# Four transformer layers with attention and mixture-of-experts updates on one residual

A Trainium2 kernel in raw Bass, and a series of changes to it. Each change is traced through the code, then its result is given.

The residual `x` stays in SBUF as 16 blocks of 128 tokens by 256 features, and eight stages update it in turn before `store` writes it out. Each step of a stage opens an `nc.Block()` with one instruction stream for each engine it uses, and most streams loop over the 16 blocks with `Fori`. GpSimd stages a block in `xs`, TensorE transposes it and does the matmuls into fixed PSUM banks, ScalarE copies and applies functions, and VectorE folds the result into `x`. Within a block, counting semaphores order the engines, with wait values computed from the loop index; between steps, the end of the `nc.Block()` does. `route` picks experts per token into `comb`, and `experts` runs all of them in a two-buffer pipeline, scaling each output by its column of `comb`.

## The inputs

The reference program's inputs, by name, type and shape:

~~~text
x: float32 [16, 128, 256]
ctx_2048: float32 [16, 128, 256]
mask_BxS2_bk0: bool [16, 128]
g_xattn: float32 [4]
g_ffn: float32 [4]
L0_xattn_decay: float32 []
L0_xattn_W_in: float32 [256, 256]
L0_xattn_b_in: float32 [256]
L0_xattn_W_out: float32 [256, 256]
L0_xattn_b_out: float32 [256]
L0_xattn_gamma: float32 [256]
L0_xattn_beta: float32 [256]
L0_ffn_weight: float32 [256, 256]
L0_ffn_scale_weight: float32 [256]
L0_ffn_bias: float32 [256]
L1_ffn_router_w: float32 [16, 256]
L1_ffn_w_gate: float32 [16, 256, 176]
L1_ffn_w_up: float32 [16, 256, 176]
L1_ffn_w_down: float32 [16, 176, 256]
L1_ffn_sh_gate: float32 [256, 704]
L1_ffn_sh_up: float32 [256, 704]
L1_ffn_sh_down: float32 [704, 256]
L1_ffn_sh_gate_w: float32 [256, 1]
L2_xattn_Wq: float32 [256, 256]
L2_xattn_Wk: float32 [256, 256]
L2_xattn_Wv: float32 [256, 256]
L2_ffn_wa: float32 [256, 16]
L2_ffn_rg: float32 [16, 256, 128]
L2_ffn_rgb: float32 [16, 128]
L2_ffn_rw1: float32 [16, 256, 128]
L2_ffn_rb1: float32 [16, 128]
L2_ffn_rw2: float32 [16, 128, 256]
L2_ffn_rb2: float32 [16, 256]
L2_ffn_sg: float32 [2, 256, 128]
L2_ffn_sgb: float32 [2, 128]
L2_ffn_sw1: float32 [2, 256, 128]
L2_ffn_sb1: float32 [2, 128]
L2_ffn_sw2: float32 [2, 128, 256]
L2_ffn_sb2: float32 [2, 256]
L3_xattn_gamma: float32 []
L3_ffn_gate_weight: float32 [16, 256]
L3_ffn_expert_bias: float32 [16]
L3_ffn_gate_proj: float32 [16, 128, 256]
L3_ffn_up_proj: float32 [16, 128, 256]
L3_ffn_down_proj: float32 [16, 256, 128]
L3_ffn_shared_gate: float32 [128, 256]
L3_ffn_shared_up: float32 [128, 256]
L3_ffn_shared_down: float32 [256, 128]
~~~

## The kernel

This version passes the check below. Parts that the changes do not touch are left out, as marked.

~~~python
from contextlib import ExitStack
import concourse.bass as bass
from concourse import mybir
F32 = mybir.dt.float32
BF16 = mybir.dt.bfloat16
U8 = mybir.dt.uint8
ALU = mybir.AluOpType
ACT = mybir.ActivationFunctionType
AX = mybir.AxisListType
ds = bass.ds
P = 128
NB = 16
D = 256
C = D // P
NE = 16
PAD = 24
FILL = -3.0e38
BARRED = -2.9e38
TAKEN = -3.2e38
LN_EPS = 1e-5
STOP = 99
class Chain:
    def __init__(self, eng, sem, base=0):
        self.eng, self.sem, self.base, self.n = eng, sem, base, 0
    def __call__(self, ins):
        ins.then_inc(self.sem, 1)
        self.n += 1
        self.eng.wait_ge(self.sem, self.base + self.n)
        return ins
def flat(ap):
    return ap.rearrange("p a b -> p (a b)")
def build(nc, io):
    with ExitStack() as top:
        _build(nc, io, top)
def _build(nc, io, top):
    def sb(name, shape, dt=F32, at=None):
        return (at or top).enter_context(nc.sbuf_tensor(name, shape, dt))
    bank = [top.enter_context(nc.psum_tensor(f"bank{i}", [P, 512], F32)) for i in range(8)]
    x = sb("x", [P, NB, D])
    xn = sb("xn", [P, NB, D])
    ctx = sb("ctx", [P, NB, D])
    ctxT = sb("ctxT", [P, NB, C, P])
    weights = sb("weights", [P, 24320])
    ident = sb("ident", [P, P])
    ones = sb("ones", [P, P])
    neg_half = sb("neg_half", [P, 64])
    mean = sb("mean", [P, NB])
    rstd = sb("rstd", [P, NB])
    comb = sb("comb", [P, NB, 20])
    xs = sb("xs", [P, 2, D])
    xT = sb("xT", [P, 2, C, P])
    small = {k: sb(k, list(io[k].shape), U8 if k == "mask" else F32)
             for k in ("mask", "g_xattn", "g_ffn", "decay", "l0_win", "l0_bin", "l0_wout", "l0_bout", "l0_gamma",
                       "l0_beta", "l0_w", "l0_scale", "l0_bias", "l1_router", "l2_router", "l3_router",
                       "l2_wq", "l2_wk", "l2_wv", "l2_b2", "l3_gamma", "l3_ebias")}
    gbias = sb("gbias", [3, 18 * 256], BF16)
    tg_x = sb("tg_x", [P, 4])
    tg_f = sb("tg_f", [P, 4])
    inputs_loaded = top.enter_context(nc.semaphore("inputs_loaded"))
    moe_loaded = [top.enter_context(nc.semaphore(f"moe_loaded{i}")) for i in range(3)]
    out_stored = top.enter_context(nc.semaphore("out_stored"))
    MOE = {1: dict(E=20, I=176, parts=2, k=4), 2: dict(E=18, I=128, parts=1, k=2), 3: dict(E=17, I=128, parts=1, k=4)}
    def moe_views(layer):
        m = MOE[layer]
        n = m["E"] * C * 2 * m["I"]
        kp = m["I"] // m["parts"]
        gu = weights[:, 0:n].rearrange("p (e c i) -> p e c i", e=m["E"], c=C)
        dn = weights[0:kp, n:n + m["E"] * m["parts"] * D].rearrange("p (e k d) -> p e k d", e=m["E"], k=m["parts"])
        return gu, dn, kp
    def load_experts(eng, layer):
        gu, dn, _ = moe_views(layer)
        eng.dma_start(gu, io[f"l{layer}_gu"]).then_inc(moe_loaded[layer - 1], 16)
        eng.dma_start(dn, io[f"l{layer}_dn"]).then_inc(moe_loaded[layer - 1], 16)
    def carver():
        at = [18 * (2 * D + D)]
        def carve(shape):
            n = 1
            for k in shape[1:]:
# ... lines 79 to 88 left out
    def setup():
        with ExitStack() as st:
            sem = lambda n: st.enter_context(nc.semaphore(n))
# ... lines 92 to 100 left out
            def _(sp):
                sp.dma_start(x[:], io["x"]).then_inc(inputs_loaded, 16)
                for k in small:
                    sp.dma_start(small[k][:], io[k]).then_inc(inputs_loaded, 16)
                sp.dma_start(ctx[:], io["ctx"]).then_inc(inputs_loaded, 16)
                sp.dma_start(ctxT[:], io["ctxT"]).then_inc(inputs_loaded, 16)
                load_experts(sp, 1)
            @block.scalar
            def _(act):
                for i in range(9):
                    if i:
                        act.wait_ge(b_done, i)
                    act.dma_start(b_raw[:], io["l2_gub"][:, i * 512:(i + 1) * 512]).then_inc(b_in, 16)
                act.wait_ge(inputs_loaded, 16 * (len(small) + 3))
                nc.scalar.activation(tg_x[:], small["g_xattn"][:], ACT.Tanh)
                nc.scalar.activation(tg_f[:], small["g_ffn"][:], ACT.Tanh)
            @block.gpsimd
            def _(pool):
                nc.gpsimd.memset(ident[:], 0.0).then_inc(cleared, 1)
                nc.gpsimd.memset(ones[:], 1.0)
                nc.gpsimd.memset(neg_half[:], -0.5)
                pool.wait_ge(cleared, 1)
                nc.gpsimd.affine_select(out=ident[:], in_=ident[:], compare_op=ALU.not_equal, fill=1.0, base=0,
                                        pattern=[[-1, P]], channel_multiplier=1)
            @block.vector
            def _(dve):
                step = Chain(dve, own)
                for i in range(9):
                    dve.wait_ge(b_in, 16 * (i + 1))
                    cols = slice(i * 512, (i + 1) * 512)
                    step(nc.vector.tensor_copy(parts[0][:], b_raw[:]))
                    step(nc.vector.tensor_tensor(b_one[:], b_raw[:], parts[0][:], ALU.subtract))
                    step(nc.vector.tensor_copy(parts[1][:], b_one[:]))
                    step(nc.vector.tensor_tensor(b_one[:], b_one[:], parts[1][:], ALU.subtract))
                    step(nc.vector.tensor_copy(gbias[0:3, cols], b_one[:]))
                    step(nc.vector.tensor_copy(gbias[0:2, cols], parts[1][0:2, :]))
                    nc.vector.tensor_copy(gbias[0:1, cols], parts[0][0:1, :]).then_inc(b_done, 1)
                    dve.wait_ge(b_done, i + 1)
    def normalize(name, affine=None):
        src = x if affine is None else xn
        with ExitStack() as st:
            sem = lambda n: st.enter_context(nc.semaphore(f"{name}_{n}"))
# ... lines 143 to 167 left out
            def _(pool):
                pool.wait_ge(var_ready, 1)
                nc.gpsimd.tensor_tensor(rstd[:], tmp[:, 1, :], neg_half[:, 0:NB], ALU.pow).then_inc(rstd_ready, 1)
    def decay_summary():
        with ExitStack() as st:
            sem = lambda n: st.enter_context(nc.semaphore(f"l0a_{n}"))
            own, pe_done, act_done = sem("own"), sem("pe"), sem("act")
            e_ready = sem("e")
            K = sb("K", [P, 1], F32, st)
# ... lines 177 to 183 left out
            def _(act):
                nc.scalar.activation(K[:], small["decay"][:], ACT.Exp, scale=-1.0).then_inc(e_ready, 1)
            @block.vector
            def _(dve):
# ... lines 188 to 232 left out
    def decay_add():
        with ExitStack() as st:
            own = st.enter_context(nc.semaphore("l0b_own"))
            tmp = sb("l0b_tmp", [P, 2, 1, D], F32, st)
            gg = sb("l0b_gg", [P, 2, 1, D], F32, st)
            block = st.enter_context(nc.Block())
            @block.vector
            def _(dve):
                step = Chain(dve, own)
                step(nc.vector.tensor_scalar(gg[:, 0, 0, :], small["l0_gamma"][:], tg_x[:, 0:1], None, ALU.mult))
                step(nc.vector.tensor_scalar(gg[:, 1, 0, :], small["l0_beta"][:], tg_x[:, 0:1], None, ALU.mult))
                with dve.Fori(0, NB) as t:
                    step = Chain(dve, own, t * 3 + 2)
                    xt = x[:, ds(t, 1), :]
                    step(nc.vector.tensor_tensor(tmp[:, 0], xn[:, ds(t, 1), :], gg[:, 0], ALU.mult))
                    step(nc.vector.tensor_tensor(tmp[:, 0], tmp[:, 0], gg[:, 1], ALU.add))
                    step(nc.vector.tensor_tensor(xt, xt, tmp[:, 0], ALU.add))
    def linear():
        with ExitStack() as st:
            sem = lambda n: st.enter_context(nc.semaphore(f"l0f_{n}"))
# ... lines 253 to 258 left out
            def _(pool):
                with pool.Fori(0, NB) as t:
                    pool.wait_ge(turned, t + 1)
                    nc.gpsimd.tensor_copy(xs[:, 0:1, :], xn[:, ds(t, 1), :]).then_inc(staged, 1)
            @block.tensor
            def _(pe):
                pe.sem_inc(turned, 1)
                pe.wait_ge(w_ready, 4)
                with pe.Fori(0, NB) as t:
                    pe.wait_ge(staged, t + 1)
                    for c in range(C):
                        last = nc.tensor.transpose(bank[0][:, c * P:(c + 1) * P], xs[:, 0, c * P:(c + 1) * P], ident[:])
                    last.then_inc(turned, 1)
                    pe.wait_ge(xT_ready, t + 1)
                    pe.wait_ge(used, t + 1)
                    for c in range(C):
                        last = nc.tensor.matmul(bank[1][:, 0:D], xT[:, 0, c, :], w[:, c, :], start=(c == 0),
                                                stop=(c == C - 1))
                    last.then_inc(y_ready, 1)
            @block.scalar
            def _(act):
                with act.Fori(0, NB) as t:
                    act.wait_ge(turned, t + 2)
                    nc.scalar.copy(flat(xT[:, 0]), bank[0][:, 0:D]).then_inc(xT_ready, 1)
            @block.vector
            def _(dve):
                step = Chain(dve, w_ready)
                for c in range(C):
                    step(nc.vector.tensor_tensor(w[:, c, :], w[:, c, :], small["l0_scale"][:], ALU.mult))
                step(nc.vector.tensor_scalar(flat(w[:]), flat(w[:]), tg_f[:, 0:1], None, ALU.mult))
                step(nc.vector.tensor_scalar(small["l0_bias"][:], small["l0_bias"][:], tg_f[:, 0:1], None, ALU.mult))
                dve.sem_inc(used, 1)
                with dve.Fori(0, NB) as t:
                    step = Chain(dve, own, t)
                    xt = x[:, ds(t, 1), :]
                    dve.wait_ge(y_ready, t + 1)
                    nc.vector.tensor_tensor(xt, xt, bank[1][:, 0:D].rearrange("p (a d) -> p a d", a=1),
                                            ALU.add).then_inc(used, 1)
                    dve.wait_ge(used, t + 2)
                    step(nc.vector.tensor_tensor(xt, xt, small["l0_bias"][:].rearrange("p (a d) -> p a d", a=1),
                                                 ALU.add))
    def masked_attention():
        with ExitStack() as st:
            sem = lambda n: st.enter_context(nc.semaphore(f"l1a_{n}"))
# ... lines 303 to 314 left out
            def _(pool):
                with pool.Fori(0, NB) as b:
                    pool.wait_ge(turned, b + 1)
                    nc.gpsimd.tensor_copy(xs[:, 0:1, :], xn[:, ds(b, 1), :]).then_inc(staged, 1)
            @block.tensor
            def _(pe):
                pe.sem_inc(turned, 1)
                with pe.Fori(0, NB) as b:
                    pe.wait_ge(staged, b + 1)
                    for c in range(C):
                        last = nc.tensor.transpose(bank[0][:, c * P:(c + 1) * P], xs[:, 0, c * P:(c + 1) * P], ident[:])
                    last.then_inc(turned, 1)
                    pe.wait_ge(xT_ready, b + 1)
                    for c in range(C):
                        last = nc.tensor.matmul(bank[1][:, 0:P], xT[:, 0, c, :], flat(ctxT[:, ds(b, 1), c, :]),
                                                start=(c == 0), stop=(c == C - 1))
                    last.then_inc(s_ready, 1)
                    pe.wait_ge(exp_ready, b + 1)
                    nc.tensor.transpose(bank[2][:, 0:P], e[:], ident[:]).then_inc(e_turned, 1)
                    pe.wait_ge(eT_ready, b + 1)
                    nc.tensor.matmul(bank[3][:, 0:D], eT[:], flat(ctx[:, ds(b, 1), :]), start=True,
                                     stop=True).then_inc(y_ready, 1)
            @block.scalar
            def _(act):
                with act.Fori(0, NB) as b:
                    act.wait_ge(turned, b + 2)
                    nc.scalar.copy(flat(xT[:, 0]), bank[0][:, 0:D]).then_inc(xT_ready, 1)
                    act.wait_ge(bias_ready, b + 1)
                    nc.scalar.activation(e[:], score[:], ACT.Exp, bias=top1[:, 0:1],
                                         accum_out=top1[:, 1:2]).then_inc(exp_ready, 1)
# ... lines 345 to 365 left out
    def many_heads():
        H, HD = 32, 8
        carve = carver()
        with ExitStack() as st:
            sem = lambda n: st.enter_context(nc.semaphore(f"l2a_{n}"))
# ... lines 371 to 377 left out
            rn = carve([P, 2, H])
            qk = carve([P, 2, D])
            qT = carve([P, C, P])
            kT = carve([P, C, P])
            qm = carve([P, C, 4, P])
            rowmask = carve([P, 4, P])
            v = carve([P, H, HD + 1])
            e = carve([P, 3, 4, P])
            inv = carve([P, H])
            o = carve([P, H, HD])
            block = st.enter_context(nc.Block())
            @block.sync
            def _(sp):
                load_experts(sp, 2)
            @block.gpsimd
            def _(pool):
                nc.gpsimd.memset(rowmask[:], 1.0).then_inc(mask_ready, 1)
                nc.gpsimd.memset(v[:], 1.0).then_inc(mask_ready, 1)
                pool.wait_ge(mask_ready, 2)
                for g in range(4):
                    rm = rowmask[32 * g:32 * g + 32]
                    nc.gpsimd.affine_select(out=rm, in_=rm, compare_op=ALU.is_ge, fill=0.0, base=0,
                                            pattern=[[-HD, 4], [0, P]], channel_multiplier=1).then_inc(mask_ready, 1)
                pool.wait_ge(mask_ready, 6)
                for g in range(4):
                    rm = rowmask[32 * g:32 * g + 32]
                    nc.gpsimd.affine_select(out=rm, in_=rm, compare_op=ALU.is_ge, fill=0.0, base=HD - 1,
                                            pattern=[[HD, 4], [0, P]], channel_multiplier=-1).then_inc(mask_ready, 1)
                pool.wait_ge(mask_ready, 10)
                with pool.Fori(0, NB) as b:
                    pool.wait_ge(turned, b + 1)
                    nc.gpsimd.tensor_copy(xs[:, 0:1, :], xn[:, ds(b, 1), :]).then_inc(staged, 1)
                    pool.wait_ge(p_ready, b + 1)
                    nc.gpsimd.tensor_copy(flat(cT[:]), ctxT[:, ds(b, 1), :, :].rearrange("p a c m -> p (a c m)")).then_inc(staged, 1)
                    pool.wait_ge(sq_ready, b + 1)
                    nc.gpsimd.tensor_tensor(flat(rn[:]), flat(ss[:]), neg_half[:], ALU.pow).then_inc(pow_done, 1)
            @block.tensor
            def _(pe):
                pe.sem_inc(turned, 1)
                pe.sem_inc(p_ready, 1)
                with pe.Fori(0, NB) as b:
                    pe.wait_ge(staged, b * 2 + 1)
                    for c in range(C):
                        last = nc.tensor.transpose(bank[0][:, c * P:(c + 1) * P], xs[:, 0, c * P:(c + 1) * P], ident[:])
                    last.then_inc(turned, 1)
                    pe.wait_ge(staged, b * 2 + 2)
                    pe.wait_ge(xT_ready, b + 1)
                    for i, (lhs, w) in enumerate(((xT[:, 0], "l2_wq"), (cT, "l2_wk"))):
                        for c in range(C):
                            nc.tensor.matmul(bank[1][:, i * D:(i + 1) * D], lhs[:, c, :], small[w][:, c, :],
                                             start=(c == 0), stop=(c == C - 1))
                    for c in range(C):
                        last = nc.tensor.matmul(bank[2][:, 0:D], cT[:, c, :], small["l2_wv"][:, c, :],
                                                start=(c == 0), stop=(c == C - 1))
                    last.then_inc(p_ready, 1)
                    pe.wait_ge(qk_ready, b + 1)
                    for i in range(2):
                        for c in range(C):
                            last = nc.tensor.transpose(bank[7 * i][:, c * P:(c + 1) * P],
                                                       qk[:, i, c * P:(c + 1) * P], ident[:])
                    last.then_inc(qk_turned, 1)
                    pe.wait_ge(q_spread, b * 2 + 2)
                    for n in range(8 + 1):
                        if n < 8:
                            c, g = divmod(n, 4)
                            rows = slice(32 * g, 32 * g + 32)
                            pe.wait_ge(e_ready, b * 8 + n)
                            nc.tensor.matmul(bank[3 + n % 3][:], kT[rows, c, :],
                                             qm[rows, c].rearrange("p j q -> p (j q)"), start=True, stop=True,
                                             tile_position=(32 * g, 0)).then_inc(s_ready, 1)
                        if n >= 1:
                            m = n - 1
                            pe.wait_ge(e_ready, b * 8 + m + 2)
                            for j in range(4):
                                h = 4 * m + j
                                last = nc.tensor.matmul(bank[6][:, h * (HD + 1):(h + 1) * (HD + 1)],
                                                        e[:, m % 3, j, :], v[:, h, :], start=True, stop=True)
                            last.then_inc(pv_done, 1)
            @block.scalar
            def _(act):
                act.sem_inc(e_ready, 1)
                with act.Fori(0, NB) as b:
                    act.wait_ge(turned, b + 2)
                    nc.scalar.copy(flat(xT[:, 0]), bank[0][:, 0:D]).then_inc(xT_ready, 1)
                    act.wait_ge(qk_turned, b + 1)
                    nc.scalar.copy(flat(kT[:]), bank[7][:, 0:D]).then_inc(q_spread, 1)
                    for n in range(8):
                        act.wait_ge(s_ready, b * 8 + n + 1)
                        if n >= 3:
                            act.wait_ge(pv_done, b * 8 + n - 2)
                        nc.scalar.activation(flat(e[:, n % 3]), bank[3 + n % 3][:], ACT.Exp,
                                             scale=HD ** -0.5).then_inc(e_ready, 1)
            @block.vector
            def _(dve):
                dve.wait_ge(mask_ready, 10)
                with dve.Fori(0, NB) as b:
                    step = Chain(dve, own, b * 8)
                    dve.wait_ge(p_ready, b + 2)
                    for i in range(2):
                        src = bank[1][:, i * D:(i + 1) * D]
                        step(nc.vector.tensor_copy(qk[:, i, :], src))
                        step(nc.vector.tensor_tensor(sq[:], qk[:, i, :], qk[:, i, :], ALU.mult))
                        ins = nc.vector.tensor_reduce(ss[:, i, :], sq[:].rearrange("p (h d) -> p h d", h=H), AX.X,
                                                      ALU.add)
                        if i == 0:
                            step(ins)
                        else:
                            step(ins)
                    nc.vector.tensor_scalar(flat(ss[:]), flat(ss[:]), 1.0 / HD, 1e-6, ALU.mult,
                                            ALU.add).then_inc(sq_ready, 1)
                    nc.vector.tensor_copy(v[:, :, 0:HD], bank[2][:, 0:D].rearrange("p (h d) -> p h d", h=H)).then_inc(y_ready, 1)
                    dve.wait_ge(pow_done, b + 1)
                    nc.vector.tensor_tensor(qk[:].rearrange("p i (h d) -> p (i h) d", h=H),
                                            qk[:].rearrange("p i (h d) -> p (i h) d", h=H),
# ... lines 492 to 509 left out
    def channel_heads():
        H, HD, L = 8, 16, D
        scale = HD ** -0.5
        carve = carver()
        with ExitStack() as st:
            sem = lambda n: st.enter_context(nc.semaphore(f"l3a_{n}"))
# ... lines 516 to 528 left out
            G = 4
            @block.sync
            def _(sp):
                load_experts(sp, 3)
            @block.gpsimd
            def _(pool):
                nc.gpsimd.memset(rowmask[:], 1.0).then_inc(mask_ready, 1)
                nc.gpsimd.memset(v[:], 1.0).then_inc(mask_ready, 1)
                pool.wait_ge(mask_ready, 2)
                for g in range(G):
                    rm = rowmask[32 * g:32 * g + 32]
                    nc.gpsimd.affine_select(out=rm, in_=rm, compare_op=ALU.is_ge, fill=0.0, base=0,
                                            pattern=[[-HD, 2], [0, L]], channel_multiplier=1).then_inc(mask_ready, 1)
                pool.wait_ge(mask_ready, 6)
                for g in range(G):
                    rm = rowmask[32 * g:32 * g + 32]
                    nc.gpsimd.affine_select(out=rm, in_=rm, compare_op=ALU.is_ge, fill=0.0, base=HD - 1,
                                            pattern=[[HD, 2], [0, L]], channel_multiplier=-1).then_inc(mask_ready, 1)
                pool.wait_ge(mask_ready, 10)
                with pool.Fori(0, NB) as b:
                    pool.wait_ge(x_done, b + 1)
                    nc.gpsimd.tensor_copy(xs[:, 0:1, :], xn[:, ds(b, 1), :]).then_inc(staged, 1)
                    for c in range(C):
                        nc.gpsimd.tensor_copy(v[:, c, :, 0:HD],
                                              flat(ctxT[:, ds(b, 1), c, :]).rearrange("p (h d) -> p h d", h=H)
                                              ).then_inc(v_ready, 1)
# ... lines 555 to 597 left out
            def _(act):
                with act.Fori(0, NB) as b:
                    for n in range(8):
                        act.wait_ge(m_ready, b * 8 + n + 1)
                        if n >= 2:
                            act.wait_ge(e_turned, b * 8 + n - 1)
                        for j in range(2):
                            nc.scalar.activation(e[:, n % 2, j, :], bank[n % 2][:, j * L:(j + 1) * L], ACT.Exp,
                                                 bias=mx[:, n % 2, j:j + 1], scale=scale).then_inc(e_ready, 1)
            @block.vector
            def _(dve):
                nc.vector.tensor_tensor(gf[:], small["l3_gamma"][:], tg_x[:, 3:4], ALU.mult).then_inc(own, 1)
                dve.wait_ge(mask_ready, 10)
                dve.sem_inc(x_done, 1)
                with dve.Fori(0, NB) as b:
# ... lines 613 to 629 left out
                    for qh in range(2):
                        dve.wait_ge(pv_done, b * 8 + 4 * (qh + 1))
                        pv = bank[4 + qh][:, 0:H * (HD + 1)].rearrange("p (h d) -> p h d", h=H)
                        step(nc.vector.reciprocal(inv[:], pv[:, :, HD]))
                        nc.vector.tensor_tensor(o[:, qh], pv[:, :, 0:HD], inv[:].unsqueeze(2).broadcast_to([P, H, HD]),
                                                ALU.mult).then_inc(o_ready, 1)
                        dve.wait_ge(o_ready, b * 2 + qh + 1)
                    dve.wait_ge(o_turned, b + 1)
                    step(nc.vector.scalar_tensor_tensor(flat(x[:, ds(b, 1), :]), bank[6][:, 0:D], gf[:, 0:1],
                                                        flat(x[:, ds(b, 1), :]), ALU.mult, ALU.add))
                    dve.sem_inc(x_done, 1)
    def route(layer):
        m = MOE[layer]
        R = 17 if layer == 1 else 16
        router = small[f"l{layer}_router"]
        with ExitStack() as st:
            sem = lambda n: nc.alloc_semaphore(f"r{layer}_{n}")
            staged, turned, xT_ready, l_ready, own, act_done, to_act, taken = (
                sem(n) for n in ("staged", "turned", "xT", "l", "own", "act", "ta", "taken"))
            carve = carver()
            t = lambda n, s: sb(f"r{layer}_{n}", s, F32, st) if layer == 1 else carve(s)
            lg = t("lg", [P, NB, R])
            prob = t("prob", [P, NB, PAD])
            rep = t("rep", [P, NB, PAD])
            best = t("best", [P, NB, 8])
            row = t("row", [P, 3, NB])
            block = st.enter_context(nc.Block())
            @block.gpsimd
            def _(pool):
                with pool.Fori(0, NB) as i:
                    pool.wait_ge(turned, i + 1)
                    nc.gpsimd.tensor_copy(xs[:, 0:1, :], xn[:, ds(i, 1), :]).then_inc(staged, 1)
            @block.tensor
            def _(pe):
                pe.sem_inc(turned, 1)
                with pe.Fori(0, NB) as i:
                    pe.wait_ge(staged, i + 1)
                    for c in range(C):
                        last = nc.tensor.transpose(bank[0][:, c * P:(c + 1) * P], xs[:, 0, c * P:(c + 1) * P], ident[:])
                    last.then_inc(turned, 1)
                    pe.wait_ge(xT_ready, i + 1)
                    pe.wait_ge(taken, i + 1)
                    for c in range(C):
                        last = nc.tensor.matmul(bank[1][:, 0:R], xT[:, 0, c, :], router[:, c, :], start=(c == 0),
                                                stop=(c == C - 1))
                    last.then_inc(l_ready, 1)
            @block.scalar
            def _(act):
                with act.Fori(0, NB) as i:
                    act.wait_ge(turned, i + 2)
                    nc.scalar.copy(flat(xT[:, 0]), bank[0][:, 0:D]).then_inc(xT_ready, 1)
                act.wait_ge(to_act, 1)
                if layer == 1:
                    nc.scalar.activation(prob[:, :, 0:NE], prob[:, :, 0:NE], ACT.Exp).then_inc(act_done, 1)
                    nc.scalar.activation(row[:, 2, :], lg[:, :, NE], ACT.Sigmoid).then_inc(act_done, 1)
                else:
                    nc.scalar.activation(lg[:], lg[:], ACT.Sigmoid).then_inc(act_done, 1)
            @block.vector
            def _(dve):
                bc = lambda a, n=NE: a.unsqueeze(2).broadcast_to([P, NB, n])
                nc.vector.memset(prob[:], FILL).then_inc(own, 1)
                nc.vector.memset(best[:], FILL).then_inc(own, 1)
                dve.sem_inc(taken, 1)
                with dve.Fori(0, NB) as i:
# ... lines 694 to 707 left out
                else:
# ... lines 709 to 713 left out
                    else:
# ... lines 715 to 728 left out
                        step(nc.vector.tensor_tensor(g1[:], hi[:, :, :, 0], hi[:, :, :, 1], ALU.max))
                        step(nc.vector.tensor_tensor(g2[:], hi[:, :, :, 0], hi[:, :, :, 1], ALU.min))
                        step(nc.vector.tensor_tensor(lo[:, :, :, 0], lo[:, :, :, 0], lo[:, :, :, 1], ALU.max))
                        step(nc.vector.tensor_tensor(g2[:], g2[:], lo[:, :, :, 0], ALU.max))
                        step(nc.vector.tensor_tensor(g1[:], g1[:], g2[:], ALU.add))
                        rank = t("rank", [P, NB, 4])
                        cmp = t("cmp", [P, NB])
                        step(nc.vector.memset(rank[:], 0.0))
                        for j in range(4):
                            for g in range(j + 1, 4):
                                step(nc.vector.tensor_tensor(cmp[:], g1[:, :, j], g1[:, :, g], ALU.is_ge))
                                step(nc.vector.tensor_tensor(rank[:, :, g], rank[:, :, g], cmp[:], ALU.add))
                                step(nc.vector.tensor_tensor(cmp[:], g1[:, :, g], g1[:, :, j], ALU.is_gt))
                                step(nc.vector.tensor_tensor(rank[:, :, j], rank[:, :, j], cmp[:], ALU.add))
                        step(nc.vector.tensor_scalar(rank[:], rank[:], 1.5, None, ALU.is_lt))
                        r4 = rank[:].unsqueeze(3).broadcast_to([P, NB, 4, 4])
                        step(nc.vector.tensor_scalar(g2[:], rank[:], -1.0, -BARRED, ALU.add, ALU.mult))
                        step(nc.vector.tensor_tensor(g4, g4, r4, ALU.mult))
                        step(nc.vector.tensor_tensor(g4, g4, g2[:].unsqueeze(3).broadcast_to([P, NB, 4, 4]), ALU.add))
                for i in range(NB):
                    nc.vector.max(best[:, i, :], prob[:, i, 0:NE]).then_inc(own, 1)
                step.n += NB
                dve.wait_ge(own, 2 + step.n)
                step(nc.vector.memset(best[:, :, m["k"]:8], FILL))
                for i in range(NB):
                    nc.vector.match_replace(rep[:, i, :], best[:, i, :], prob[:, i, :], TAKEN).then_inc(own, 1)
# ... lines 755 to 770 left out
                if layer == 1:
                    step(nc.vector.tensor_scalar(row[:, 2, :], row[:, 2, :], tg_f[:, 1:2], None, ALU.mult))
                    step(nc.vector.tensor_copy(comb[:, :, NE:NE + n], bc(row[:, 2, :], n)))
                else:
                    step(nc.vector.memset(comb[:, :, NE:NE + n], 1.0))
                    step(nc.vector.tensor_scalar(comb[:, :, NE:NE + n], comb[:, :, NE:NE + n],
                                                 tg_f[:, layer:layer + 1], None, ALU.mult))
    def experts(layer):
        m = MOE[layer]
        E, I, parts = m["E"], m["I"], m["parts"]
        gu_w, dn_w, kp = moe_views(layer)
        func = ACT.Gelu if layer == 2 else ACT.Silu
        with ExitStack() as st:
            sem = lambda n: nc.alloc_semaphore(f"m{layer}_{n}")
            (staged, turned, xT_ready, gu_ready, sg_ready, h_ready, h_turned, hT_ready, y_ready, acc_done, own,
             c_turned, cT_ready, b_ready, ones_ready) = (sem(n) for n in (
                "staged", "turned", "xT", "gu", "sg", "h", "ht", "hT", "y", "acc", "own", "ct", "cT", "b", "one"))
            sg = sb(f"sg{layer}", [P, 2, I], F32, st)
            h = sb(f"h{layer}", [P, 2, I], F32, st)
            hT = sb(f"hT{layer}", [kp, 2, parts, P], F32, st)
            ones3 = sb(f"ones3{layer}", [3, P], BF16, st)
            cs = sb(f"cs{layer}", [P, 20], F32, st)
            cT = sb(f"cT{layer}", [20, P], F32, st)
            block = st.enter_context(nc.Block())
            GU, HT, Y = bank[0:2], bank[2:4], bank[4:6]
            XT = bank[6]
            if layer == 2:
                gb = gbias[:].rearrange("p (e n) -> p e n", e=E)
            @block.gpsimd
            def _(pool):
                with pool.Fori(0, NB) as t:
                    pool.wait_ge(turned, t + 1)
                    if layer == 2:
                        nc.gpsimd.tensor_copy(cs[:, 0:E], flat(comb[:, ds(t, 1), 0:E]))
                    nc.gpsimd.tensor_copy(xs[:, 0:1, :], xn[:, ds(t, 1), :]).then_inc(staged, 1)
            @block.tensor
            def _(pe):
                pe.sem_inc(turned, 1)
                pe.wait_ge(moe_loaded[layer - 1], 32)
                pe.wait_ge(ones_ready, 1)
                def gate_up(b, w, bias):
                    for c in range(C):
                        last = nc.tensor.matmul(GU[b][:, 0:2 * I], xT[:, 0, c, :], w[c], start=(c == 0),
                                                stop=(c == C - 1 and bias is None))
                    if bias is not None:
                        last = nc.tensor.matmul(GU[b][:, 0:2 * I], ones3[:], bias, start=False, stop=True)
                    last.then_inc(gu_ready, 1)
                def turn(b, at_count):
                    pe.wait_ge(h_ready, at_count)
                    for k in range(parts):
                        last = nc.tensor.transpose(HT[b][0:kp, k * P:(k + 1) * P], h[:, b, k * kp:(k + 1) * kp],
                                                   ident[:])
                    last.then_inc(h_turned, 1)
                def down(b, w, at_count):
                    pe.wait_ge(hT_ready, at_count)
                    pe.wait_ge(acc_done, at_count)
                    for k in range(parts):
                        last = nc.tensor.matmul(Y[b][:, 0:D], hT[:, b, k, :], w[k], start=(k == 0),
                                                stop=(k == parts - 1))
                    last.then_inc(y_ready, 1)
                with pe.Fori(0, NB) as t:
# ... lines 832 to 838 left out
                    if layer == 2:
                        nc.tensor.matmul(bank[7][:, 0:D], cT[0:E, :], small["l2_b2"][:], start=True,
                                         stop=True).then_inc(c_turned, 1)
                    st_w = lambda e: [gu_w[:, e, c, :] for c in range(C)]
                    st_d = lambda e: [dn_w[:, e, k, :] for k in range(parts)]
# ... lines 844 to 846 left out
                    n = (E - 2) // 2
                    with pe.Fori(0, n) as j:
                        for u in range(2):
                            gu_e = gu_w[:, 2:2 + 2 * n].rearrange("p (j u) c i -> p j u c i", u=2)
                            dn_e = dn_w[:, 0:2 * n].rearrange("p (j u) k d -> p j u k d", u=2)
                            bias = None
                            if layer == 2:
                                bias = flat(gb[:, 2:2 + 2 * n, :].rearrange("p (j u) n -> p j u n", u=2)[:, ds(j, 1), u, :])
                            gate_up(u, [flat(gu_e[:, ds(j, 1), u, c, :]) for c in range(C)], bias)
                            turn(1 - u, t * E + j * 2 + (u + 2))
                            down(u, [flat(dn_e[:, ds(j, 1), u, k, :]) for k in range(parts)], t * E + j * 2 + (u + 1))
                    if E % 2:
                        gate_up(0, st_w(E - 1), None)
                        turn(1, t * E + (E - 1))
                        down((E - 3) % 2, st_d(E - 3), t * E + (E - 2))
                    turn((E - 1) % 2, t * E + E)
                    down((E - 2) % 2, st_d(E - 2), t * E + (E - 1))
                    down((E - 1) % 2, st_d(E - 1), t * E + E)
            @block.scalar
            def _(act):
                def gate(b, at_count):
                    act.wait_ge(gu_ready, at_count)
                    nc.scalar.activation(sg[:, b, :], GU[b][:, 0:I], func).then_inc(sg_ready, 1)
                def move(b, at_count):
                    act.wait_ge(h_turned, at_count)
                    nc.scalar.copy(hT[:, b].rearrange("p k t -> p (k t)"), HT[b][0:kp, 0:parts * P]).then_inc(hT_ready, 1)
                with act.Fori(0, NB) as t:
                    act.wait_ge(turned, t + 2)
                    if layer == 2:
                        nc.scalar.copy(cT[0:E, :], XT[0:E, D:D + P])
                    nc.scalar.copy(flat(xT[:, 0]), XT[:, 0:D]).then_inc(xT_ready, 1)
                    gate(0, t * E + 1)
                    gate(1, t * E + 2)
                    move(0, t * E + 1)
                    with act.Fori(0, (E - 2) // 2) as j:
                        for u in range(2):
                            gate(u, t * E + j * 2 + (u + 3))
                            move(1 - u, t * E + j * 2 + (u + 2))
                    if E % 2:
                        gate(0, t * E + E)
                        move(1, t * E + (E - 1))
                    move((E - 1) % 2, t * E + E)
            @block.vector
            def _(dve):
                nc.vector.memset(ones3[:], 1.0).then_inc(ones_ready, 1)
                dve.sem_inc(acc_done, 2)
                def hidden(b, at_count):
                    dve.wait_ge(sg_ready, at_count)
                    nc.vector.tensor_tensor(h[:, b, :], sg[:, b, :], GU[b][:, I:2 * I], ALU.mult).then_inc(h_ready, 1)
                with dve.Fori(0, NB) as t:
                    xt = flat(x[:, ds(t, 1), :])
                    def add(b, scalar, at_count):
                        dve.wait_ge(y_ready, at_count)
                        dve.wait_ge(acc_done, at_count + 1)
                        nc.vector.scalar_tensor_tensor(xt, Y[b][:, 0:D], scalar, xt, ALU.mult,
                                                       ALU.add).then_inc(acc_done, 1)
                    if layer == 2:
# ... lines 904 to 908 left out
                        dve.wait_ge(own, t * 2 + 2)
                    ct = comb[:, ds(t, 1), :].rearrange("p a e -> p (a e)")
                    hidden(0, t * E + 1)
                    hidden(1, t * E + 2)
                    n = (E - 2) // 2
                    with dve.Fori(0, n) as j:
                        for u in range(2):
                            hidden(u, t * E + j * 2 + (u + 3))
                            cu = comb[:, :, 0:2 * n].rearrange("p t (j u) -> p t j u", u=2)[:, ds(t, 1), ds(j, 1), u]
                            add(u, cu.rearrange("p a b -> p (a b)"), t * E + j * 2 + (u + 1))
                    if E % 2:
                        hidden(0, t * E + E)
                        add((E - 3) % 2, ct[:, E - 3:E - 2], t * E + (E - 2))
                    add((E - 2) % 2, ct[:, E - 2:E - 1], t * E + (E - 1))
                    add((E - 1) % 2, ct[:, E - 1:E], t * E + E)
    def store():
        with ExitStack() as st:
            block = st.enter_context(nc.Block())
            @block.sync
            def _(sp):
                sp.dma_start(io["out"], x[:]).then_inc(out_stored, 16)
                for k in range(3):
                    if STOP > (0, 4, 6)[k]:
                        sp.wait_ge(moe_loaded[k], 32)
                sp.wait_ge(out_stored, 16)
    def l0_attn():
        normalize("n0")
        decay_summary()
        normalize("n1", affine=True)
        decay_add()
    def mixture(layer):
        normalize(f"nf{layer}")
        with nc.cleanup_on_exit():
            route(layer)
            experts(layer)
    stages = [l0_attn, lambda: (normalize("n2"), linear()), lambda: (normalize("n3"), masked_attention()),
              lambda: mixture(1), lambda: (normalize("n4"), many_heads()), lambda: mixture(2),
              lambda: (normalize("n5"), channel_heads()), lambda: mixture(3)]
    setup()
    for stage in stages[:STOP]:
        stage()
    store()
def kernel(**inputs):
    import numpy as np
# ... lines 953 to 955 left out
    def rows(a):
        return np.broadcast_to(a.reshape(1, -1), (P, a.size))
    def chunks(a):
        return a.reshape(C, P, -1).transpose(1, 0, 2)
    def gate_up(gate, up):
        gu = np.concatenate([gate, up], axis=2)
        return gu.reshape(gu.shape[0], C, P, -1).transpose(2, 0, 1, 3)
    def down(d, parts):
        return d.reshape(d.shape[0], parts, -1, D).transpose(2, 0, 1, 3)
    def join(*a):
# ... lines 966 to 998 left out
    for name, a in arrays.items():
        a = np.ascontiguousarray(a)
        sent[f"in_{name}"] = a
        io[name] = nc.dram_tensor(f"in_{name}", a.shape, mybir.dt.from_np(a.dtype), kind="ExternalInput").ap()
    io["out"] = nc.dram_tensor("out_x", [P, NB, D], F32, kind="ExternalOutput").ap()
# ... lines 1004 to 1007 left out
~~~

## The check

Each version is built for the chip and then run in the instruction-level simulator with its race detector on. The run must end, and the outputs must be finite and agree with the reference within bounds. A version can fail by a data race (a PSUM bank conflict among them), a semaphore race, a deadlock, NaN or inf, wrong values, a read of memory that it has not written, or a refusal by the build. The simulator fills memory that was never written with NaN and refuses most reads of bytes that still belong to an earlier tile.

## Change 1, to the kernel above

~~~diff
--- before.py
+++ after.py
@@ -781,7 +781,7 @@
         gu_w, dn_w, kp = moe_views(layer)
         func = ACT.Gelu if layer == 2 else ACT.Silu
         with ExitStack() as st:
-            sem = lambda n: nc.alloc_semaphore(f"m{layer}_{n}")
+            sem = lambda n: st.enter_context(nc.semaphore(f"m{layer}_{n}"))
             (staged, turned, xT_ready, gu_ready, sg_ready, h_ready, h_turned, hT_ready, y_ready, acc_done, own,
              c_turned, cT_ready, b_ready, ones_ready) = (sem(n) for n in (
                 "staged", "turned", "xT", "gu", "sg", "h", "ht", "hT", "y", "acc", "own", "ct", "cT", "b", "one"))
~~~

The semaphores of `experts` are now entered on its `ExitStack` through `nc.semaphore` instead of being taken with `nc.alloc_semaphore` inside `nc.cleanup_on_exit()`. Two things are to be checked: whether every wait and increment on them, such as those on `acc_done`, has finished before the stack releases them, and whether each later holder of a released semaphore finds it at zero.

`block = st.enter_context(nc.Block())` comes after the semaphores and the `sb` buffers, and an `ExitStack` unwinds in reverse, so the block closes before any semaphore is given back. In layer 1 `acc_done` receives 2 from `dve.sem_inc(acc_done, 2)` and 16 × 20 from `add`, 322 in all; the highest wait is 321. The last increment sits on the last write of `x`. `linear`'s first GpSimd copy from `xn` waits only for `turned` at 1, which PE grants by itself, and just the close of `normalize`'s block lies between it and VectorE's writes of `xn`, which carry no increment, so the kernel rests on a block's close to complete such writes. By the PSUM page of the Trainium skill, an engine-attached increment fires on completion, so count 322 is in before the release.

`decay_summary` releases `e_ready` with a count on it through the same `nc.semaphore`. `decay_add` then takes `l0b_own`, and its `Chain` with base 0 waits for 1 and 2 before the loop reads `gg`; a leftover count would let those waits pass at once. The kernel passes with these waits, so `l0b_own` starts at zero, and later holders likely do too. The eight of `route` stay under `nc.cleanup_on_exit()`, and `route` already took them after scoped releases, those of `normalize`.

Verdict: it passes the check.

Result: the version passed the check.

## Change 2, to the kernel above

~~~diff
--- before.py
+++ after.py
@@ -643,7 +643,7 @@
         R = 17 if layer == 1 else 16
         router = small[f"l{layer}_router"]
         with ExitStack() as st:
-            sem = lambda n: nc.alloc_semaphore(f"r{layer}_{n}")
+            sem = lambda n: st.enter_context(nc.semaphore(f"r{layer}_{n}"))
             staged, turned, xT_ready, l_ready, own, act_done, to_act, taken = (
                 sem(n) for n in ("staged", "turned", "xT", "l", "own", "act", "ta", "taken"))
             carve = carver()
~~~

The eight semaphores of `route` are now scoped to its `ExitStack` through `nc.semaphore`, while `experts` still takes its own with `nc.alloc_semaphore` under `nc.cleanup_on_exit()`. Two things are to be checked: whether the last increments of `taken`, `turned` and `own` have landed before the scope closes, and whether `experts` starts from zero on any semaphore that `route` releases.

`turned` gets 1 from `pe.sem_inc(turned, 1)` and 16 from the transposes, and ScalarE's last `act.wait_ge(turned, i + 2)` asks for 17, all of them. In both branches the last VectorE instruction goes through `step`, which waits for the full count of `own`. PE's highest wait on `taken` is 16, so no PE wait covers an increment beyond that; the block does. `nc.Block()` is entered after the semaphores and closes before them. The kernel already leans on that close: layer 2's first GpSimd copy from `comb` into `cs` waits only for `turned` at 1, which PE grants itself, so nothing else orders it after `route`'s VectorE writes.

`experts` calls `nc.alloc_semaphore` after the release. In the kernel above `route` made that same call after `normalize` had released scoped semaphores such as `rstd_ready`, which holds 1, and its waits, such as `act.wait_ge(to_act, 1)`, count from zero. The semaphores that `experts` takes therefore likely start at zero too. A leftover 17 would let ScalarE read `XT` before the transposes; likely `experts` finds none.

Verdict: it passes the check.

Result: the version passed the check.

## Change 3, on top of change 2

~~~diff
--- before.py
+++ after.py
@@ -742,7 +742,7 @@
                                 step(nc.vector.tensor_tensor(rank[:, :, j], rank[:, :, j], cmp[:], ALU.add))
                         step(nc.vector.tensor_scalar(rank[:], rank[:], 1.5, None, ALU.is_lt))
                         r4 = rank[:].unsqueeze(3).broadcast_to([P, NB, 4, 4])
-                        step(nc.vector.tensor_scalar(g2[:], rank[:], -1.0, -BARRED, ALU.add, ALU.mult))
+                        step(nc.vector.tensor_scalar(g2[:], rank[:], -1.0, -FILL, ALU.add, ALU.mult))
                         step(nc.vector.tensor_tensor(g4, g4, r4, ALU.mult))
                         step(nc.vector.tensor_tensor(g4, g4, g2[:].unsqueeze(3).broadcast_to([P, NB, 4, 4]), ALU.add))
                 for i in range(NB):
@@ -796,6 +796,17 @@
             XT = bank[6]
             if layer == 2:
                 gb = gbias[:].rearrange("p (e n) -> p e n", e=E)
+            def pairs(eng, first, body):
+                n = (E - first) // 2
+                with eng.Fori(0, n) as j:
+                    for u in range(2):
+                        body(j * 2 + (first + u), u, j)
+                if (E - first) % 2:
+                    body(E - 1, 0, None)
+            def at(view, e, u, j):
+                if j is None:
+                    return view[:, E - 1:E]
+                return view[:, 2 + u::2][:, ds(j, 1)]
             @block.gpsimd
             def _(pool):
                 with pool.Fori(0, NB) as t:
@@ -858,7 +869,7 @@
                     if E % 2:
                         gate_up(0, st_w(E - 1), None)
                         turn(1, t * E + (E - 1))
-                        down((E - 3) % 2, st_d(E - 3), t * E + (E - 2))
+                        down(1, st_d(E - 3 + 0), t * E + (E - 2)) if False else down((E - 3) % 2, st_d(E - 3), t * E + (E - 2))
                     turn((E - 1) % 2, t * E + E)
                     down((E - 2) % 2, st_d(E - 2), t * E + (E - 1))
                     down((E - 1) % 2, st_d(E - 1), t * E + E)
~~~

The group-limited branch of `route` now bars groups with `FILL` instead of `BARRED`, and `experts` gains two uncalled helpers and a conditional around one `down` call. Two things are to be checked: whether `match_replace` writes `TAKEN` over only the chosen experts among the first `NE` columns when `best` is padded with `FILL`, and whether the conditional issues exactly the former `down`.

`prob` is set to `FILL` over all 24 columns, and `nc.vector.max` reads only the 16 of `0:NE`, so columns 16 to 23 are `FILL` padding. The `rank` comparisons give the four groups distinct ranks, and `is_lt` with 1.5 leaves 1 for two groups and 0 for two. For a barred group `g2` is now (0 - 1) × 3.0e38, `g4` is multiplied by 0, and the sum is exactly `FILL`. Eight of the 16 expert columns hold it, where the version it starts from put -2.9e38.

`best` keeps `m["k"]` scores, 2 or 4 after layer 1, and the memset fills its other 6 or 4 entries with `FILL`. `match_replace` looks each entry up in `prob`. Those entries belong to the padding, but barred experts now equal them and lie in front of it. As many of them as `best` has `FILL` entries receive `TAKEN` like chosen experts, so experts that the router barred count as selected and `add` folds their outputs into `x`.

At the conditional, `if False` evaluates only `down((E - 3) % 2, st_d(E - 3), t * E + (E - 2))`; `pairs` and `at` are never called. The selection alone makes the output wrong.

Verdict: it gives wrong values.

Result: the version gave wrong values.

~~~text
output 0 (16, 128, 256): relative error 1.257e-01 (under 2e-2 is asked for); farthest at (8, 126, 34): -0.07937121391296387 for 6.364743232727051
~~~

## Change 4, to the kernel above

This one passes the check and is taken as given; later changes start from it.

~~~diff
--- before.py
+++ after.py
@@ -49,7 +49,7 @@
     comb = sb("comb", [P, NB, 20])
     xs = sb("xs", [P, 2, D])
     xT = sb("xT", [P, 2, C, P])
-    small = {k: sb(k, list(io[k].shape), U8 if k == "mask" else F32)
+    small = {k: sb(k, list(io[k].shape), BF16 if k == "none" else (U8 if k == "mask" else F32))
              for k in ("mask", "g_xattn", "g_ffn", "decay", "l0_win", "l0_bin", "l0_wout", "l0_bout", "l0_gamma",
                        "l0_beta", "l0_w", "l0_scale", "l0_bias", "l1_router", "l2_router", "l3_router",
                        "l2_wq", "l2_wk", "l2_wv", "l2_b2", "l3_gamma", "l3_ebias")}
@@ -796,6 +796,17 @@
             XT = bank[6]
             if layer == 2:
                 gb = gbias[:].rearrange("p (e n) -> p e n", e=E)
+            def pairs(eng, first, body):
+                n = (E - first) // 2
+                with eng.Fori(0, n) as j:
+                    for u in range(2):
+                        body(j * 2 + (first + u), u, j)
+                if (E - first) % 2:
+                    body(E - 1, 0, None)
+            def at(view, e, u, j):
+                if j is None:
+                    return view[:, E - 1:E]
+                return view[:, 2 + u::2][:, ds(j, 1)]
             @block.gpsimd
             def _(pool):
                 with pool.Fori(0, NB) as t:
@@ -858,7 +869,7 @@
                     if E % 2:
                         gate_up(0, st_w(E - 1), None)
                         turn(1, t * E + (E - 1))
-                        down((E - 3) % 2, st_d(E - 3), t * E + (E - 2))
+                        down(1, st_d(E - 3 + 0), t * E + (E - 2)) if False else down((E - 3) % 2, st_d(E - 3), t * E + (E - 2))
                     turn((E - 1) % 2, t * E + E)
                     down((E - 2) % 2, st_d(E - 2), t * E + (E - 1))
                     down((E - 1) % 2, st_d(E - 1), t * E + E)
@@ -918,7 +929,7 @@
                             add(u, cu.rearrange("p a b -> p (a b)"), t * E + j * 2 + (u + 1))
                     if E % 2:
                         hidden(0, t * E + E)
-                        add((E - 3) % 2, ct[:, E - 3:E - 2], t * E + (E - 2))
+                        add(1, ct[:, E - 3:E - 2], t * E + (E - 2)) if False else add((E - 3) % 2, ct[:, E - 3:E - 2], t * E + (E - 2))
                     add((E - 2) % 2, ct[:, E - 2:E - 1], t * E + (E - 1))
                     add((E - 1) % 2, ct[:, E - 1:E], t * E + E)
     def store():
~~~

## Change 5, on top of change 4

~~~diff
--- before.py
+++ after.py
@@ -49,7 +49,7 @@
     comb = sb("comb", [P, NB, 20])
     xs = sb("xs", [P, 2, D])
     xT = sb("xT", [P, 2, C, P])
-    small = {k: sb(k, list(io[k].shape), BF16 if k == "none" else (U8 if k == "mask" else F32))
+    small = {k: sb(k, list(io[k].shape), U8 if k == "mask" else F32)
              for k in ("mask", "g_xattn", "g_ffn", "decay", "l0_win", "l0_bin", "l0_wout", "l0_bout", "l0_gamma",
                        "l0_beta", "l0_w", "l0_scale", "l0_bias", "l1_router", "l2_router", "l3_router",
                        "l2_wq", "l2_wk", "l2_wv", "l2_b2", "l3_gamma", "l3_ebias")}
@@ -781,7 +781,7 @@
         gu_w, dn_w, kp = moe_views(layer)
         func = ACT.Gelu if layer == 2 else ACT.Silu
         with ExitStack() as st:
-            sem = lambda n: nc.alloc_semaphore(f"m{layer}_{n}")
+            sem = lambda n: st.enter_context(nc.semaphore(f"m{layer}_{n}"))
             (staged, turned, xT_ready, gu_ready, sg_ready, h_ready, h_turned, hT_ready, y_ready, acc_done, own,
              c_turned, cT_ready, b_ready, ones_ready) = (sem(n) for n in (
                 "staged", "turned", "xT", "gu", "sg", "h", "ht", "hT", "y", "acc", "own", "ct", "cT", "b", "one"))
@@ -929,7 +929,7 @@
                             add(u, cu.rearrange("p a b -> p (a b)"), t * E + j * 2 + (u + 1))
                     if E % 2:
                         hidden(0, t * E + E)
-                        add(1, ct[:, E - 3:E - 2], t * E + (E - 2)) if False else add((E - 3) % 2, ct[:, E - 3:E - 2], t * E + (E - 2))
+                        add((E - 3) % 2, ct[:, E - 3:E - 2], t * E + (E - 2))
                     add((E - 2) % 2, ct[:, E - 2:E - 1], t * E + (E - 1))
                     add((E - 1) % 2, ct[:, E - 1:E], t * E + E)
     def store():
~~~

The semaphores of `experts` move from `nc.alloc_semaphore` to `nc.semaphore` on its `ExitStack`, and the dtype expression of `small` and one `add` call return to their plain forms. Two things are to be checked: whether all engines are done with semaphores such as `y_ready` and `acc_done` before release, and whether the semaphores start at zero in each layer's `experts` and for later holders.

In layer 3, with `E` = 17, `down` raises `y_ready` 16 × 17 = 272 times, and the last `add` waits for 15 × 17 + 17 = 272, so PE's increments on it are all waited for. `acc_done` ends at 2 + 272 = 274 against a highest wait of 273. That last increment belongs to the final `scalar_tensor_tensor` on `x`. The `ExitStack` holds semaphores, then buffers, then `nc.Block()`, and unwinds from the block. `linear`'s first GpSimd copy from `xn` waits only for `turned` at 1, which PE grants by itself, and just the close of `normalize`'s block lies between it and VectorE's writes of `xn`, which carry no increment, so a block's close completes such writes. Here it completes that instruction, and its increment with it, before the semaphores are released.

The start value matters: `dve.sem_inc(acc_done, 2)` grants PE the two `Y` banks, and a leftover count would let `down` overwrite one before `add` read it. `linear` takes scoped semaphores after `normalize("n2")` has released `rstd_ready` at 1, and `pe.wait_ge(w_ready, 4)` needs exactly the four `Chain` steps that scale `w` and the bias. `nc.semaphore` thus handed `linear` zero, and here it likely does the same for each layer's `experts` and for later holders; the next layer's `route` calls `nc.alloc_semaphore` after scoped releases, as `route` already did after `normalize`.

The dtype and `add` edits restore the branches that were already taken.

Verdict: it passes the check.

Result: the version passed the check.
